# A change to a kernel

A Trainium2 kernel in raw Bass. Each change is traced through the code before it is run; then its result is given, and at the end why.

## The inputs

From the reference program:

~~~python
kernel_name = 'mk_adaln_d1_jaxref_r8_2c10f5'
~~~

The reference program's inputs, by name, type and shape:

~~~text
L0_attn_hidden_states: float32 [16, 256, 128]
L0_attn_Wq: float32 [256, 128]
L0_attn_Wk: float32 [256, 128]
L0_attn_Wv: float32 [128, 128]
L0_attn_Wo: float32 [128, 128]
L0_ffn_Ws: float32 [128, 8]
L0_ffn_bs: float32 [8]
L0_ffn_W1: float32 [8, 128, 512]
L0_ffn_b1: float32 [8, 512]
L0_ffn_W2: float32 [8, 512, 128]
L0_ffn_b2: float32 [8, 128]
L0_c: float32 [16, 128]
L0_wmod: float32 [128, 768]
~~~

## The kernel

This version passes the check below. Parts that the changes do not touch are left out, as marked.

~~~python
import concourse.bass as bass
from concourse import mybir
from contextlib import ExitStack
def adaln_block_kernel(
    nc: bass.Bass,
    x: bass.AP,
    wqk: bass.AP,
    wv: bass.AP,
    wo: bass.AP,
    ws: bass.AP,
    bs: bass.AP,
    w1: bass.AP,
    b1: bass.AP,
    w2: bass.AP,
    b2: bass.AP,
    c: bass.AP,
    wmod: bass.AP,
    out: bass.AP,
):
    fp32 = mybir.dt.float32
    bf16 = mybir.dt.bfloat16
    fp16 = mybir.dt.float16
    i32 = mybir.dt.int32
    u32 = mybir.dt.uint32
    ALU = mybir.AluOpType
    ACT = mybir.ActivationFunctionType
    AX = mybir.AxisListType
    P = 128
    NTOK, D = x.shape
    NB = c.shape[0]
    SEQ = NTOK // NB
    NT = NTOK // P
    HD = 8
    PAIRS = D // HD // 2
    FD = 16
    UT = 4
    UTOK = UT * P
    UNITS = NT // UT
    BK = 64
    NE = ws.shape[1]
    F = w1.shape[2]
    FC = F // P
    CAP = NTOK // NE
    CT = CAP // P
    EPS_LN = 1e-5
    EPS_DEN = 2e-12
    ROW = 2 * D + NE
    NC = 8
    NXG = 5
    NACT = 1024
    SHIFTS = [27, 24, 21, 18, 15, 12, 9, 6, 3, 0]
    COL0, COL3, COL1 = 0, 256, 320
    WH = 260
    W2 = 132
    rows = nc.dram_tensor("token_rows", (NTOK, ROW), fp32).ap()
    modrow = nc.dram_tensor("mod_rows", (3, NB * D), fp32).ap()
    ctx = ExitStack()
    with ctx:
        def sb(name, shape, dt):
            return ctx.enter_context(nc.sbuf_tensor(name, shape, dt))
        def sem(name):
            return ctx.enter_context(nc.semaphore(name))
        xall = sb("xall", [P, NT, D], fp32)
        b1_sb = sb("b1_sb", [P, NE, FC], fp32)
        b2_sb = sb("b2_sb", [P, NE, D], fp32)
        bs_sb = sb("bs_sb", [P, NE], fp32)
        ws_sb = sb("ws_sb", [P, NE], fp32)
        wqk_sb = sb("wqk_sb", [P, 4, P], fp32)
        wv_sb = sb("wv_sb", [P, 2, PAIRS * HD], fp32)
        wo_sb = sb("wo_sb", [P, D], fp32)
        ident = sb("ident", [P, P], fp32)
        ones_f = sb("ones_f", [P, P], fp32)
        mask = sb("mask", [P, 2, BK], fp32)
        gb_mod = sb("gb_mod", [NB, D], fp32)
        half_neg = sb("half_neg", [P, UT], fp32)
        modb = sb("modb", [P, 3, NB, D], fp32)
        ga_sb, cb_sb, sb_sb = (modb[:, n, :, :] for n in range(3))
        ca_t = sb("ca_t", [P, NB], fp32)
        sa_t = sb("sa_t", [P, NB], fp32)
        c_t = sb("c_t", [P, NB], fp32)
        stats1 = sb("stats1", [P, UT, 6], fp32)
        mom1 = [sb(f"mom1_{p}", [P, UT, 2], fp32) for p in range(2)]
        vare1 = sb("vare1", [P, UT], fp32)
        rstd1 = [sb(f"rstd1_{p}", [P, UT], fp32) for p in range(2)]
        xn1 = sb("xn1", [P, UT, D], fp32)
        h_t = sb("h_t", [P, UTOK], fp32)
        area = sb("area", [P, 4, 16, UTOK], bf16)
        area_f = area[:, :, :, :].rearrange("p a h t -> p (a h t)").bitcast(fp32)
        HALF = 2 * 16 * UTOK // 2
# ... lines 90 to 94 left out
        def small(n):
            at = taken[0]
            taken[0] += n * D
            v = area_f[0:NB, at:at + n * D]
            return v if n == 1 else v.rearrange("b (n d) -> b n d", n=n)
        c_sb, c_exp, c_den, c_sig, c_silu = (small(1) for _ in range(5))
        mod_sb, g_sign, g_mag, modout = small(6), small(2), small(2), small(4)
        iota_i = area_f[:, taken[0]:taken[0] + CT + CAP].bitcast(i32)
        own2 = area_f[:, taken[0] + CT + CAP:taken[0] + CT + CAP + P].rearrange("p (h e c) -> p h e c", h=2, e=NE)
        area_b = area[:, :, :, :].rearrange("p a h t -> p (a h t)")
        p_all = area_f[:, 0:NTOK // 2]
# ... lines 106 to 108 left out
        signs = area_b[:, 3 * NTOK:3 * NTOK + NACT]
        xg = [area_f[:, HALF + n * CT * ROW:HALF + (n + 1) * CT * ROW].rearrange("p (j r) -> p j r", j=CT)
              for n in range(NXG - 1)]
        xg.append(area_f[:, 0:CT * ROW].rearrange("p (j r) -> p j r", j=CT))
        at = HALF + (NXG - 1) * CT * ROW
        g_sb = area_f[:, at:at + FC * CAP].rearrange("p (k s) -> p k s", k=FC)
        at += FC * CAP
        x_t = [area_f[:, at + n * CAP:at + (n + 1) * CAP] for n in range(2)]
        at += 2 * CAP
        o_b = area_f[:, at:at + CT * D].rearrange("p (j d) -> p j d", j=CT)
        w1_sb = xall[:, :, :].rearrange("p t d -> p (t d)").rearrange("p (e f) -> p e f", e=NE)
        w2_sb = modb[:, 0:2, :, :].rearrange("p a b d -> p (a b d)").rearrange("p (e k d) -> p e k d", e=NE, k=FC)
        v_bd = [sb(f"v_bd{p}", [P, UTOK // BK, PAIRS, 32], fp32) for p in range(2)]
        wgt = [sb(f"wgt{p}", [P, 4, 2, WH], fp32) for p in range(2)]
# ... lines 123 to 144 left out
        y_n2 = y_n[:, :, :, :].rearrange("p g a d -> p (g a d)").rearrange("p (t d) -> p t d", t=2)
        h2_t = sb("h2_t", [P, SEQ], fp32)
        lg = sb("lg", [P, NE, NT], fp32)
        mx = sb("mx", [P, NT], fp32)
        sh = sb("sh", [P, NE, NT], fp32)
        ex = sb("ex", [P, NE, NT], fp32)
        sm = sb("sm", [P, NT], fp32)
        rsm = sb("rsm", [P, NT], fp32)
        pr = sb("pr", [P, NE, NT], fp32)
        pr_te = sb("pr_te", [P, NT, NE], fp32)
        cnt = sb("cnt", [P, 1], fp16)
        cnt_s = sb("cnt_s", [P, 1], fp16)
        reached = sb("reached", [P, NE * NC], fp32)
        steps_up = sb("steps_up", [P, 1], fp32)
        delta = sb("delta", [P, 1], i32)
        next_base = sb("next_base", [P, 2], i32)
        base = sb("base", [P, 2], i32)
        digits = sb("digits", [P, len(SHIFTS)], i32)
        part_i = sb("part_i", [P, 1], i32)
        fold = sb("fold", [P, NE * NC], fp16)
        fold_s = sb("fold_s", [P, NE * NC], fp16)
        own = sb("own", [P, NE * NC], fp32)
        sel = sb("sel", [P, NE], fp32)
        thr_sel = sb("thr_sel", [P, NE], fp32)
        blk32 = sb("blk32", [P, P], bf16)
        before32 = sb("before32", [P, P], bf16)
        upto = sb("upto", [P, P], bf16)
        after = sb("after", [P, P], bf16)
        slot = sb("slot", [P, CT], fp32)
        slot_i = sb("slot_i", [P, CAP], mybir.dt.int16)
        pick = sb("pick", [P, 2, 4, 2 * NT + 1], bf16)
        pick_t = sb("pick_t", [P, 4, P], bf16)
        n_tile = sb("n_tile", [P, 4], bf16)
        first = sb("first", [P, 4], fp32)
        begun = sb("begun", [P, 4, CAP], bf16)
        low = sb("low", [P, 2, CT, P], bf16)
        inside = sb("inside", [P, NE, CT], fp32)
        tok_i = sb("tok_i", [P, NE, CT], i32)
        idx = sb("idx", [P, NE, CT], i32)
        o_sb = [sb(f"o_sb{n}", [P, CT, D], fp32) for n in range(2)]
        ps = ctx.enter_context(nc.psum_tensor("ps", [P, 8, 512], fp32))
        B_F2, B_PV, B_FR, B_PO = 4, 5, 6, 7
        T_BANK = 0
        SLOT_BANK = [6, 0, 1, 2, 3, 7, 4, 5]
        s_x = sem("x_loaded")
        s_x1t = sem("second_unit_loaded")
        s_wa = sem("projection_weights_loaded")
        s_wb = sem("output_weights_loaded")
        s_wf = sem("ffn_weights_loaded")
        s_c = sem("cond_loaded")
        s_k0 = sem("consts_zeroed")
        s_const = sem("consts_ready")
        s_vz = sem("v_zeroed")
        s_vinit = sem("v_ones_ready")
        s_mod = [sem(f"mod_step{n}") for n in range(13)]
        s_modst = sem("mod_rows_stored")
        s_bc = sem("mod_broadcast")
        s_gbk = sem("gb_kept")
        s_gbrow = sem("gb_rows_stored")
        s_st1 = sem("ln1_stats")
        s_mo1 = sem("ln1_moments")
        s_ve1 = sem("ln1_var_eps")
        s_rs1 = sem("ln1_rstd")
        s_xn1 = sem("xn1_ready")
        s_htp = sem("h_t_psum")
        s_ht = sem("h_t_ready")
        s_qp = sem("q_psum")
        s_kp = sem("k_psum")
        s_q = sem("q_ready")
        s_k = [sem(f"k_ready{g}") for g in range(2)]
        s_hi = sem("head_index")
        s_hm = sem("head_masks")
        s_vp = sem("v_psum")
        s_v = sem("v_ready")
        s_scp = sem("scores_psum")
        s_sq = sem("squared")
        s_mk = sem("masked")
        s_pv = sem("pv_done")
        s_cs = sem("csum_ready")
# ... lines 224 to 288 left out
        s_op = sem("expert_psum")
        s_ob = sem("expert_biased")
        s_o = sem("expert_ready")
        s_sc = sem("scattered")
        NX = 3
        def wait(eng, s, v):
            if isinstance(v, int) and v <= 0:
                return
            eng.wait_ge(s, v)
        def units(eng, unit):
            unit(0, 0, True, False)
            unit(1, 1, False, False)
            with eng.Fori(0, (UNITS - 4) // 2) as it:
                for par in (0, 1):
                    unit(it * 2 + (2 + par), par, False, False)
            unit(UNITS - 2, 0, False, False)
            unit(UNITS - 1, 1, False, True)
        s_turn = sem("turn")
        def alone(eng):
            eng.sem_inc(s_turn, 1)
        block = ctx.enter_context(nc.Block())
        @block.sync
        def _(eng):
# ... lines 312 to 322 left out
            eng.dma_start(ws_sb[:, :], ws).then_inc(s_wb, 16)
            eng.dma_start(bs_sb[:, :], bs.unsqueeze(0).broadcast_to([P, NE])).then_inc(s_wb, 16)
            eng.wait_ge(s_x, 16)
            for n in range(NX - 1):
# ... lines 327 to 333 left out
            for n, t in enumerate((ga_sb, cb_sb, sb_sb)):
                eng.dma_start(t[:, :, :].rearrange("p b d -> p (b d)"),
                              modrow[n, :].unsqueeze(0).broadcast_to([P, NB * D])).then_inc(s_bc, 16)
            def store_x1(v, bb, last=False):
                if last:
                    eng.wait_ge(s_x1l, 1)
                else:
                    eng.wait_ge(s_x1, 2 * v + bb + 2)
                eng.dma_start(out[bass.ds((v * 2 + bb) * SEQ, SEQ), :].rearrange("(t p) d -> p t d", p=P),
                              x1[bb][:, :, :]).then_inc(s_x1o[bb], 16)
            def store_h2(v, bb, last=False):
                if last:
                    eng.wait_ge(s_h2l, 1)
                else:
                    eng.wait_ge(s_h2, 2 * v + bb + 1)
                eng.dma_start(rows[bass.ds((v * 2 + bb) * SEQ, SEQ), 0:D].rearrange("(t p) d -> p t d", p=P),
                              h2[bb][:, :, :]).then_inc(s_h2o[bb], 16)
            def unit(u, par, first, last):
                if not first:
                    for bb in range(2):
                        store_x1(u - 1, bb)
                        store_h2(u - 1, bb)
# ... lines 356 to 360 left out
            for e in range(NE):
                eng.dma_start(w2_sb[:, e, :, :], w2[e, :, :].rearrange("(k p) d -> p k d", p=P)).then_inc(s_wf, 16)
            eng.wait_ge(s_pte, 1)
            with nc.allow_non_contiguous_dma(reason="eight probabilities a token"):
                eng.dma_start(rows[:, 2 * D:ROW].rearrange("(t p) e -> p t e", p=P), pr_te[:, :, :]).then_inc(s_pro, 16)
        @block.gpsimd
        def _(eng):
# ... lines 368 to 386 left out
            eng.dma_start(b2_sb[:, :, :].rearrange("p e d -> p (e d)"),
                          b2.rearrange("e d -> (e d)").unsqueeze(0).broadcast_to([P, NE * D])).then_inc(s_bias, 16)
            def routing_constants():
                nc.gpsimd.memset(own2[:, :, :, :], 1.0)
# ... lines 391 to 407 left out
                nc.gpsimd.iota(part_i[:, :], pattern=[[0, 1]], base=0, channel_multiplier=1)
                nc.gpsimd.iota(iota_i[:, 0:CT], pattern=[[P, CT]], base=0, channel_multiplier=1)
                nc.gpsimd.iota(iota_i[:, CT:CT + CAP], pattern=[[1, CAP]], base=0, channel_multiplier=0).then_inc(s_ci, 1)
                eng.wait_ge(s_ci, 1)
                nc.gpsimd.affine_select(out=own2[:, :, :, :], in_=own2[:, :, :, :], compare_op=ALU.is_ge, fill=0.0,
                                        base=NC - 1, pattern=[[NE * NC, 2], [NC, NE], [0, NC]], channel_multiplier=-1)
                nc.gpsimd.affine_select(out=blk32[:, :], in_=blk32[:, :], compare_op=ALU.is_ge, fill=0.0, base=31,
                                        pattern=[[32, 4], [0, 32]], channel_multiplier=-1)
                nc.gpsimd.tensor_copy(slot[:, :], iota_i[:, 0:CT])
                nc.gpsimd.tensor_copy(slot_i[:, :], iota_i[:, CT:CT + CAP]).then_inc(s_ci, 1)
                eng.wait_ge(s_ci, 2)
                nc.gpsimd.tensor_tensor(own[:, :].rearrange("p (e c) -> p e c", e=NE), own2[:, 0, :, :], own2[:, 1, :, :],
                                        ALU.add)
                nc.gpsimd.tensor_tensor(fold[:, :], ident[:, 0:P // 2], ident[:, P // 2:P], ALU.add).then_inc(s_ci, 1)
                eng.wait_ge(s_ci, 3)
                nc.gpsimd.tensor_scalar(fold_s[:, :], fold[:, :], -0.5, None, ALU.mult)
                nc.gpsimd.affine_select(out=before32[:, :], in_=blk32[:, :], compare_op=ALU.is_gt, fill=0.0, base=0,
                                        pattern=[[1, P]], channel_multiplier=-1).then_inc(s_cb, 1)
            def rstd(n, s_mo, s_ve, s_rs, mom, vare, rs):
                cols = vare.shape[1]
                eng.wait_ge(s_mo, n + 1)
                alone(eng)
                nc.gpsimd.tensor_scalar(vare, mom[:, :, 1], EPS_LN, None, ALU.add).then_inc(s_ve, 1)
                eng.wait_ge(s_ve, n + 1)
                nc.gpsimd.tensor_tensor(rs, vare, half_neg[:, 0:cols], ALU.pow).then_inc(s_rs, 1)
            def rstd1_of(n, par):
                rstd(n, s_mo1, s_ve1, s_rs1, mom1[par], vare1[:, :], rstd1[par][:, :])
            def rstd2_of(v, bb):
                rstd(2 * v + bb, s_mo2, s_ve2, s_rs2, mom2, vare2[:, :], rstd2[:, :])
            def residual_add(v, bb):
                eng.wait_ge(s_x1o[bb], 16 * v + 16)
                eng.wait_ge(s_ga, 2 * v + bb + 1)
                t0 = v * UT + 2 * bb
                nc.gpsimd.tensor_tensor(x1[bb][:, :, :], gated[:, :, :], xall[:, bass.ds(t0, 2), :], ALU.add)\
                    .then_inc(s_x1, 1)
            def modulate2(v, bb):
                eng.wait_ge(s_h2o[bb], 16 * v + 16)
                n = 2 * v + bb
                eng.wait_ge(s_xn2, n + 1)
                b = v * 2 + bb
                nc.gpsimd.tensor_tensor(h2c[:, :, :], xn2[:, :, :],
                                        cb_sb[:, bass.ds(b, 1), :].broadcast_to([P, 2, D]), ALU.mult).then_inc(s_h2c, 1)
                eng.wait_ge(s_h2c, n + 2)
                nc.gpsimd.tensor_tensor(h2[bb][:, :, :], h2c[:, :, :],
                                        sb_sb[:, bass.ds(b, 1), :].broadcast_to([P, 2, D]), ALU.add).then_inc(s_h2, 1)
            def normalise1(u, par):
                eng.wait_ge(s_rs1, u + 1)
                wait(eng, s_htp, u)
                per_token = lambda t: t.unsqueeze(2).broadcast_to([P, UT, D])
                nc.gpsimd.tensor_tensor(xc1[:, :, :], xall[:, bass.ds(u * UT, UT), :], per_token(mom1[par][:, :, 0]),
                                        ALU.subtract).then_inc(s_xc1, 1)
                eng.wait_ge(s_xc1, u + 1)
                k = nc.gpsimd.tensor_tensor(xn1[:, :, :], xc1[:, :, :], per_token(rstd1[par][:, :]), ALU.mult)
                k.then_inc(s_xn1, 1)
            rstd1_of(0, 0)
            normalise1(0, 0)
            rstd1_of(1, 1)
            def unit(u, par, first, last):
                v = u - 1
                if not last:
                    normalise1(u + 1, 1 - par)
                if first:
                    eng.wait_ge(s_mod[9], 1)
                    nc.gpsimd.tensor_copy(gb_mod[:, :], modout[:, 3, :]).then_inc(s_gbk, 1)
                    routing_constants()
                    eng.wait_ge(s_bc, 48)
                    eng.wait_ge(s_x, 16 * NX)
                if not first:
                    residual_add(v, 0)
                    rstd2_of(v, 0)
                    residual_add(v, 1)
                    modulate2(v, 0)
                    rstd2_of(v, 1)
                    modulate2(v, 1)
                if not (isinstance(u, int) and u >= UNITS - 2):
                    rstd1_of(u + 2, par)
            units(eng, unit)
            v = UNITS - 1
            residual_add(v, 0)
            rstd2_of(v, 0)
            modulate2(v, 0)
            rstd2_of(v, 1)
            eng.wait_ge(s_gbk, 1)
            eng.dma_start(rows[:, D:2 * D].rearrange("(b n) d -> b n d", b=NB),
                          gb_mod[:, :].unsqueeze(1).broadcast_to([NB, SEQ, D])).then_inc(s_gbrow, 16)
            def gather(e, j0=0, j1=CT):
                if j0 == 0:
                    eng.wait_ge(s_idx, e + 1)
                    if e >= NXG:
                        eng.wait_ge(s_o, e - NXG + 1)
                for j in range(j0, j1):
                    eng.indirect_dma_start(out=xg[e % NXG][:, j, :], out_offset=None, in_=rows[:, :],
                                           in_offset=bass.IndirectOffsetOnAxis(ap=idx[:, e, j:j + 1].bitcast(u32), axis=0))\
                       .then_inc(s_xg[e % NXG], 16)
            def scatter(e):
                eng.wait_ge(s_o, e + 1)
                if e:
                    eng.wait_ge(s_sc, 16 * CT * e)
                for j in range(CT):
                    eng.indirect_dma_start(out=out[:, :],
                                           out_offset=bass.IndirectOffsetOnAxis(ap=idx[:, e, j:j + 1].bitcast(u32), axis=0),
                                           in_=o_sb[e % 2][:, j, :], in_offset=None, compute_op=ALU.add)\
                       .then_inc(s_sc, 16)
            for bb in range(2):
                eng.wait_ge(s_x1o[bb], 16 * UNITS + 16)
                eng.wait_ge(s_h2o[bb], 16 * UNITS + 16)
            eng.wait_ge(s_gbrow, 16)
            eng.wait_ge(s_pro, 16)
            for e in range(NXG):
                gather(e)
            scatter(0)
            gather(5, 0, 2)
            scatter(1)
            gather(5, 2, 4)
            scatter(2)
            gather(6, 0, 2)
            scatter(3)
            gather(6, 2, 4)
            scatter(4)
            gather(7, 0, 2)
            scatter(5)
            gather(7, 2, 4)
            scatter(6)
            scatter(7)
            eng.wait_ge(s_sc, 16 * CT * NE)
        @block.scalar
        def _(eng):
            eng.wait_ge(s_c, 16)
            nc.scalar.activation(c_exp[:, :], c_sb[:, :], ACT.Exp, scale=-1.0).then_inc(s_mod[0], 1)
            eng.wait_ge(s_const, 1)
            for p in range(2):
                k = nc.scalar.activation(v_bd[p][:, :, :, :].rearrange("p j r d -> p (j r d)")
                                         .rearrange("p (a b) -> p a b", b=P),
                                         ones_f[:, :].unsqueeze(1).broadcast_to([P, 16, P]), ACT.Copy, scale=0.0)
            k.then_inc(s_vz, 1)
            def q_copy(u, g, par):
                eng.wait_ge(s_qp, 2 * u + g + 1)
                nc.scalar.activation(q_sb[par][g], ps[:, B_FR if g else B_F2, :], ACT.Copy).then_inc(s_q, 1)
            def k_copy(u, par):
                eng.wait_ge(s_kp, 2 * u + 1)
                eng.wait_ge(s_hm, 3)
                src = ps[:, B_FR, :].rearrange("p (b k) -> p b k", k=BK)
                for h in range(2):
                    k = nc.scalar.activation(k_bd[par][0][:, :, h, :], src, ACT.Copy, scale=head_m[:, h:h + 1])
                k.then_inc(s_k[0], 1)
            def modulate1(u):
                eng.wait_ge(s_htp, u + 1)
                for bb in range(2):
                    b = u * 2 + bb
                    k = nc.scalar.activation(h_t[:, bb * SEQ:(bb + 1) * SEQ], ps[:, B_FR, bb * SEQ:(bb + 1) * SEQ],
                                             ACT.Identity, scale=ca_t[:, bass.ds(b, 1)], bias=sa_t[:, bass.ds(b, 1)])
                k.then_inc(s_ht, 1)
            def v_copies(u, par):
                eng.wait_ge(s_vp, u + 1)
                for rows_of, at in ((slice(BK, P), HD + 1), (slice(0, BK), 0)):
                    k = nc.scalar.activation(v_bd[par][rows_of, :, :, at:at + HD].rearrange("p j r d -> p (j r) d"),
                                             ps[rows_of, B_F2, :].rearrange("p (a d) -> p a d", d=HD), ACT.Copy)
                k.then_inc(s_v, 1)
            def square(u, qd, bb, half):
                eng.wait_ge(s_scp, 6 * u + 3 * qd + bb + 2)
                wait(eng, s_pv, 4 * u + 2 * qd + bb - 1)
                k = nc.scalar.activation(wgt[bb][:, 2 * half:2 * half + 2, :, 0:256],
                                         ps[:, 2 * half:2 * half + 2, :].rearrange("p c (a q) -> p c a q", a=2),
                                         ACT.Square, scale=0.25, bias=1.0)
                if half:
                    k.then_inc(s_sq, 1)
            def square2(u, qd):
                eng.wait_ge(s_scp, 6 * u + 3 * qd + 1)
                wait(eng, s_pv, 4 * u + 2 * qd - 2)
                nc.scalar.activation(wgt2[qd][:, :, :, 0:2 * BK],
                                     ps[:, 0:4, 0:4 * BK].rearrange("p c (b q) -> p c b q", b=2),
                                     ACT.Square, scale=0.25, bias=1.0).then_inc(s_sq, 1)
            def h2_copy(v, bb, bank=B_PO):
                eng.wait_ge(s_h2p, 2 * v + bb + 1)
                nc.scalar.activation(h2_t[:, :], ps[:, bank, 0:SEQ], ACT.Copy).then_inc(s_h2t, 1)
# ... lines 583 to 620 left out
            nc.scalar.activation(pr_rep[:, NT // 2:NT, :, :],
                                 pr[:, :, NT // 2:NT].rearrange("p e t -> p t e").unsqueeze(3)
                                 .broadcast_to([P, NT // 2, NE, NC]), ACT.Copy).then_inc(s_rep[1], 1)
            nc.scalar.activation(pr_te[:, :, :].rearrange("p t e -> p e t"), pr[:, :, :], ACT.Copy).then_inc(s_pte, 1)
            for n in range(2, 4):
# ... lines 626 to 645 left out
        def _(eng):
            eng.sem_inc(s_lg, 1)
            eng.wait_ge(s_mod[0], 1)
            nc.vector.tensor_scalar(c_den[:, :], c_exp[:, :], 1.0, None, ALU.add).then_inc(s_mod[1], 1)
            eng.wait_ge(s_mod[1], 1)
            nc.vector.reciprocal(c_sig[:, :], c_den[:, :]).then_inc(s_mod[2], 1)
            eng.wait_ge(s_mod[2], 1)
            nc.vector.tensor_tensor(c_silu[:, :], c_sb[:, :], c_sig[:, :], ALU.mult).then_inc(s_mod[3], 1)
            def moments1(n, par):
                wait(eng, s_mo1, n)
                for t in range(UT):
                    k = nc.vector.bn_stats(stats1[:, t, :],
                                           xall[:, bass.ds(n * UT + t, 1), :].rearrange("p o d -> p (o d)"))
                k.then_inc(s_st1, 1)
                eng.wait_ge(s_st1, n + 1)
                wait(eng, s_xn1, n - 1)
                alone(eng)
                for t in range(UT):
                    k = nc.vector.bn_aggr(mom1[par][:, t, :], stats1[:, t, :])
                k.then_inc(s_mo1, 1)
            def k_copy(u, par):
                eng.wait_ge(s_kp, 2 * u + 2)
                eng.wait_ge(s_hm, 3)
                src = ps[:, B_F2, :].rearrange("p (b k) -> p b k", k=BK)
                for h in range(2):
                    k = nc.vector.tensor_scalar(k_bd[par][1][:, :, h, :], src, head_m[:, h:h + 1], None, ALU.mult)
                k.then_inc(s_k[1], 1)
            def mask_first(u, qd, bb):
                eng.wait_ge(s_sq, 6 * u + 3 * qd + bb + 2)
                w = wgt[bb]
                m2 = mask[:, :, :].rearrange("p a q -> p (a q)").unsqueeze(1).broadcast_to([P, 4, 2 * BK])
                m1 = mask[:, 0:1, :].broadcast_to([P, 4, BK])
                d = w[:, :, 1, 0:2 * BK]
                nc.vector.scalar_tensor_tensor(d, d, 1.0, m2, ALU.add, ALU.mult)
                d = w[:, :, 0, 0:BK]
                nc.vector.scalar_tensor_tensor(d, d, 1.0, m1, ALU.add, ALU.mult).then_inc(s_mk, 1)
            def mask_2(u, qd):
                eng.wait_ge(s_sq, 6 * u + 3 * qd + 1)
                d = wgt2[qd][:, :, :, 0:BK].rearrange("p c b q -> p (c b) q")
                nc.vector.scalar_tensor_tensor(d, d, 1.0, mask[:, 0:1, :].broadcast_to([P, 8, BK]), ALU.add, ALU.mult)\
                    .then_inc(s_mk, 1)
            def y_out(Q, bb, qd):
                eng.wait_ge(s_pv, Q + 1)
                nc.vector.tensor_scalar(csum[:, 1:4], ps[:, B_PV, SEQ:SEQ + 3], csum[:, 0:1], None, ALU.add).then_inc(s_cs, 1)
                eng.wait_ge(s_cs, Q + 1)
                nc.vector.tensor_tensor(y_t[bb][:, :, qd, :].rearrange("p (i s) k -> p i s k", s=2),
                                        ps[:, B_PV, 0:SEQ].rearrange("p (i s k) -> p i s k", s=2, k=32),
                                        csum[:, :].unsqueeze(2).unsqueeze(3).broadcast_to([P, 4, 2, 32]), ALU.add)\
                    .then_inc(s_yt, 1)
# ... lines 695 to 709 left out
            def gate(v, bb, bank=B_PO):
                eng.wait_ge(s_at, 2 * v + bb + 1)
                eng.wait_ge(s_x1, 2 * v + bb + 1)
                nc.vector.tensor_tensor(gated[:, :, :], ps[:, bank, SEQ:2 * SEQ].rearrange("p (t d) -> p t d", t=2),
                                        ga_sb[:, bass.ds(v * 2 + bb, 1), :].broadcast_to([P, 2, D]), ALU.mult)\
                    .then_inc(s_ga, 1)
# ... lines 716 to 729 left out
            def normalise2(v, bb):
                n = 2 * v + bb
                eng.wait_ge(s_rs2, n + 1)
                eng.wait_ge(s_h2c, n + 1)
                for t in range(2):
                    k = nc.vector.tensor_scalar(xn2[:, t, :], x1[bb][:, t, :], mom2[:, t, 0:1], rstd2[:, t:t + 1],
                                                ALU.subtract, ALU.mult)
                k.then_inc(s_xn2, 1)
            def last_residual(v):
                eng.wait_ge(s_x1o[1], 16 * v + 16)
                eng.wait_ge(s_ga, 2 * v + 2)
                nc.vector.tensor_tensor(x1[1][:, :, :], gated[:, :, :], xall[:, v * UT + 2:v * UT + 4, :], ALU.add)\
                    .then_inc(s_x1l, 1)
            def last_modulate(v):
                b = 2 * v + 1
                eng.wait_ge(s_h2o[1], 16 * v + 16)
                eng.wait_ge(s_xn2, 2 * v + 2)
                nc.vector.tensor_tensor(y_n2, xn2[:, :, :], cb_sb[:, b:b + 1, :].broadcast_to([P, 2, D]), ALU.mult)\
                    .then_inc(s_h2cl, 1)
                eng.wait_ge(s_h2cl, 1)
                nc.vector.tensor_tensor(h2[1][:, :, :], y_n2, sb_sb[:, b:b + 1, :].broadcast_to([P, 2, D]), ALU.add)\
                    .then_inc(s_h2l, 1)
            def logits(v, bb, bank=B_PO):
                eng.wait_ge(s_lgp, 2 * v + bb + 1)
                nc.vector.tensor_tensor(lg[:, :, bass.ds(v * UT + 2 * bb, 2)],
                                        ps[:, bank, SEQ:SEQ + 2 * NE].rearrange("p (t e) -> p e t", t=2),
                                        bs_sb[:, :].unsqueeze(2).broadcast_to([P, NE, 2]), ALU.add).then_inc(s_lg, 1)
            eng.wait_ge(s_hi, 1)
            nc.vector.tensor_scalar(head_odd[:, :], head_i[:, :], FD, None, ALU.bitwise_and).then_inc(s_hm, 1)
            eng.wait_ge(s_hm, 1)
            nc.vector.tensor_scalar(head_m[:, 1:2], head_odd[:, :], 1.0 / FD, None, ALU.mult).then_inc(s_hm, 1)
            eng.wait_ge(s_hm, 2)
            nc.vector.tensor_scalar(head_m[:, 0:1], head_m[:, 1:2], -1.0, 1.0, ALU.mult, ALU.add).then_inc(s_hm, 1)
            nc.vector.tensor_scalar(row_i[:, :], head_i[:, :], 31, None, ALU.bitwise_and).then_inc(s_hm, 1)
            eng.wait_ge(s_hm, 4)
            nc.vector.tensor_scalar(eps_at[:, 0:1], row_i[:, :], HD, EPS_DEN, ALU.is_equal, ALU.mult)
            nc.vector.tensor_scalar(eps_at[:, 1:2], row_i[:, :], 2 * HD + 1, EPS_DEN, ALU.is_equal, ALU.mult).then_inc(s_hm, 1)
            eng.wait_ge(s_hm, 5)
            nc.vector.tensor_tensor(csum[:, 0:1], eps_at[:, 0:1], eps_at[:, 1:2], ALU.add).then_inc(s_hm, 1)
            eng.wait_ge(s_mod[4], 1)
            nc.vector.tensor_copy(c_t[:, :], ps[:, 0, 0:NB]).then_inc(s_mod[5], 1)
# ... lines 771 to 785 left out
            def mod_rows():
# ... lines 787 to 792 left out
                nc.vector.tensor_scalar(g_sign[:, :, :], g, 0.0, 2.0, ALU.is_ge, ALU.mult)
                nc.vector.scalar_tensor_tensor(g_mag[:, :, :], g, -1.0, g, ALU.mult, ALU.max).then_inc(s_mod[8], 1)
                eng.wait_ge(s_mod[8], 1)
                nc.vector.tensor_scalar(g_mag[:, :, :], g_mag[:, :, :], 0.25, None, ALU.max).then_inc(s_mod[8], 1)
                eng.wait_ge(s_mod[8], 2)
                nc.vector.scalar_tensor_tensor(modout[:, 0:4:3, :], g_sign[:, :, :], 1.0, g_mag[:, :, :],
# ... lines 799 to 863 left out
            def link(ins):
                done[0] += 1
                ins.then_inc(s_r, 1)
                eng.wait_ge(s_r, done[0])
# ... lines 868 to 871 left out
            eng.wait_ge(s_ex, 1)
            link(nc.vector.tensor_reduce(sm[:, :], ex[:, :, :].rearrange("p e t -> p t e"), AX.X, ALU.add))
            link(nc.vector.reciprocal(rsm[:, :], sm[:, :]))
            nc.vector.tensor_tensor(pr[:, :, :], ex[:, :, :], rsm[:, :].unsqueeze(1).broadcast_to([P, NE, NT]),
                                    ALU.mult).then_inc(s_pr, 1)
            eng.wait_ge(s_bs, 1)
            nc.vector.memset(base[:, 0:1], 0)
            nc.vector.tensor_copy(base[:, 1:2], digits[:, 0:1]).then_inc(s_bs, 1)
            eng.wait_ge(s_pr, 1)
            nc.vector.tensor_copy(pr_rep[:, 0:NT // 2, :, :],
                                  pr[:, :, 0:NT // 2].rearrange("p e t -> p t e").unsqueeze(3)
                                  .broadcast_to([P, NT // 2, NE, NC])).then_inc(s_rep[0], 1)
            for n in range(2):
                eng.wait_ge(s_ptp, n + 1)
                nc.vector.tensor_scalar(p_odd[:, 512 * n:512 * n + 512].bitcast(i32), ps[:, n, :].bitcast(i32), 1, None,
                                        ALU.bitwise_or).then_inc(s_podd, 1)
            eng.wait_ge(s_pall, 2)
            for n, shift in enumerate(SHIFTS):
# ... lines 890 to 894 left out
                with nc.allow_low_precision(reason="whole numbers up to 2048 are exact in float16"):
                    nc.vector.tensor_scalar(hits[:, c0:], p_all[:, c0:], base[:, 1:2].bitcast(fp32), 0.0, ALU.is_ge, ALU.add,
                                            accum_out=cnt[:, :]).then_inc(s_cnt, 1)
                summed = shift >= 9
                if summed:
                    nc.vector.tensor_scalar(next_base[:, 0:1], base[:, 0:1], -2.0 ** shift, None, ALU.add)
                    nc.vector.scalar_tensor_tensor(next_base[:, 1:2], base[:, 0:1], -2.0 ** shift,
                                                   digits[:, n + 1:n + 2], ALU.add, ALU.add).then_inc(s_nb, 1)
                elif not last:
                    nc.vector.tensor_copy(next_base[:, 0:1], base[:, 0:1])
                    nc.vector.tensor_tensor(next_base[:, 1:2], base[:, 0:1], digits[:, n + 1:n + 2], ALU.bitwise_or)
                eng.wait_ge(s_tot, n + 1)
                nc.vector.scalar_tensor_tensor(reached[:, :], ps[:, 4, 0:NE * NC], float(CAP if last else CAP - NACT),
                                               own[:, :], ALU.is_ge, ALU.mult, accum_out=steps_up[:, :])                    .then_inc(s_rch, 1)
                eng.wait_ge(s_rch, n + 1)
                if summed:
                    eng.wait_ge(s_nb, n + 1)
                    nc.vector.scalar_tensor_tensor(base[:, :], steps_up[:, :].broadcast_to([P, 2]), 2.0 ** shift,
                                                   next_base[:, :], ALU.mult, ALU.add).then_inc(s_bs, 1)
                    continue
                nc.vector.tensor_scalar(delta[:, :], steps_up[:, :], -1.0, 2.0 ** shift, ALU.add, ALU.mult)\
                    .then_inc(s_dl, 1)
                eng.wait_ge(s_dl, n - sum(t >= 9 for t in SHIFTS) + 1)
                if last:
                    nc.vector.tensor_tensor(base[:, 0:1], base[:, 0:1], delta[:, :], ALU.bitwise_or).then_inc(s_bs, 1)
                else:
                    nc.vector.tensor_tensor(base[:, :], next_base[:, :], delta[:, :].broadcast_to([P, 2]),
                                            ALU.bitwise_or).then_inc(s_bs, 1)
            eng.wait_ge(s_bs, len(SHIFTS) + 2)
            nc.vector.tensor_scalar(thr_sel[:, :], sel[:, :], base[:, 0:1].bitcast(fp32), None, ALU.mult)\
                .then_inc(s_ts, 1)
            eng.wait_ge(s_thp, 1)
            for h in range(2):
                thr_b = ps[:, 4, 64 + 4 * h:68 + 4 * h].unsqueeze(2).broadcast_to([P, 4, NT])
                nc.vector.tensor_tensor(pick[:, h, :, 1:NT + 1], pr[:, 4 * h:4 * h + 4, :], thr_b, ALU.is_gt)
                k = nc.vector.tensor_tensor(pick[:, h, :, NT + 1:2 * NT + 1], pr[:, 4 * h:4 * h + 4, :], thr_b, ALU.is_equal)
            k.then_inc(s_pick, 1)
            eng.wait_ge(s_ptk, 1)
            nc.vector.tensor_copy(n_tile[:, :], ps[:, 2, P - 1:512:P]).then_inc(s_nt, 1)
            eng.wait_ge(s_fp, 1)
            nc.vector.tensor_copy(first[:, :], ps[:, 3, 0:4]).then_inc(s_first, 1)
            eng.wait_ge(s_first, 1)
            for h in range(2):
                for a in range(2):
                    g = 2 * a + h
                    k = nc.vector.tensor_scalar(begun[:, g, :], slot_i[:, :], first[:, g:g + 1], None, ALU.is_ge)
                k.then_inc(s_beg, 1)
            def count_inside(e):
                eng.wait_ge(s_sl, e // 4 + 1)
                for j in range(CT):
                    k = nc.vector.tensor_scalar(low[:, e % 2, j, 0:P - 1], ps[:, SLOT_BANK[e], j * P:(j + 1) * P - 1],
                                                slot[:, j:j + 1], -float(P), ALU.is_le, ALU.add,
                                                accum_out=inside[:, e, j:j + 1])
                k.then_inc(s_in, 1)
            count_inside(0)
            for e in range(NE):
                eng.wait_ge(s_in, e + 1)
                nc.vector.scalar_tensor_tensor(tok_i[:, e, :], ps[:, SLOT_BANK[e], P - 1:512:P], float(P),
                                               inside[:, e, :], ALU.mult, ALU.add).then_inc(s_tok, 1)
                if 0 < e < NE - 1:
                    count_inside(e + 1)
                eng.wait_ge(s_tok, e + 1)
                nc.vector.tensor_scalar(idx[:, e, :], tok_i[:, e, :], NTOK - 1, None, ALU.bitwise_and).then_inc(s_idx, 1)
                if e == 0:
                    count_inside(1)
            def x_copy(e):
                eng.wait_ge(s_xtp, e + 1)
                nc.vector.tensor_copy(x_t[e % 2], ps[:, 6 + e % 2, :]).then_inc(s_xt, 1)
            eng.wait_ge(s_bias, 32)
            x_copy(0)
            for e in range(NE):
                if e + 1 < NXG + 1:
                    x_copy(e + 1)
                eng.wait_ge(s_op, e + 1)
                if e:
                    eng.wait_ge(s_o, e)
                nc.vector.tensor_tensor(o_b[:, :, :], ps[:, 4 + e % 2, :].rearrange("p (j d) -> p j d", j=CT),
                                        b2_sb[:, e:e + 1, :].broadcast_to([P, CT, D]), ALU.add).then_inc(s_ob, 1)
                eng.wait_ge(s_ob, e + 1)
                if e >= 2:
                    eng.wait_ge(s_sc, 16 * CT * (e - 1))
                g = xg[e % NXG]
                for j in range(CT):
                    k = nc.vector.scalar_tensor_tensor(o_sb[e % 2][:, j, :], o_b[:, j, :],
                                                       g[:, j, 2 * D + e:2 * D + e + 1], g[:, j, D:2 * D],
                                                       ALU.mult, ALU.mult)
                k.then_inc(s_o, 1)
                if NXG <= e < NE - 1:
                    x_copy(e + 1)
        @block.tensor
        def _(eng):
            mm = nc.tensor.matmul
            tr = nc.tensor.transpose
            def to_h_t(u):
                eng.wait_ge(s_xn1, u + 1)
                wait(eng, s_q, 2 * u)
                for t in range(UT):
                    k = tr(ps[:, B_FR, t * P:(t + 1) * P], xn1[:, t, :], ident[:, :])
                k.then_inc(s_htp, 1)
            def project_q(u, g):
                eng.wait_ge(s_ht, u + 1)
                if g:
                    eng.wait_ge(s_k[0], u + 1)
                else:
                    wait(eng, s_k[1], u)
                mm(ps[:, B_FR if g else B_F2, :], wqk_sb[:, 2 * g, :], h_t[:, :], start=True, stop=True)\
                    .then_inc(s_qp, 1)
            def project_k(u, g):
                eng.wait_ge(s_ht, u + 1)
                if g:
                    eng.wait_ge(s_v, u + 1)
                mm(ps[:, B_F2 if g else B_FR, :], wqk_sb[:, 2 * g + 1, :], h_t[:, :], start=True, stop=True)\
                    .then_inc(s_kp, 1)
            def project_v(u):
                eng.wait_ge(s_q, 2 * u + 1)
                for j in range(UTOK // BK):
                    for hh in range(2):
                        k = mm(ps[BK * hh:BK * hh + BK, B_F2, j * BK:(j + 1) * BK], h_t[:, j * BK:(j + 1) * BK],
                               wv_sb[:, hh, :], start=True, stop=True)
                k.then_inc(s_vp, 1)
            def score(par, qd, bb, key, cc, col):
                t0 = bb * SEQ
                r = slice(2 * FD * cc, 2 * FD * cc + 2 * FD)
                return mm(ps[:, cc, col:col + SEQ - key * BK],
                          k_bd[par][qd][r, 4 * bb + key, :, :].rearrange("p a k -> p (a k)"),
                          q_sb[par][qd][r, t0 + key * BK:t0 + SEQ], start=True, stop=True)
            def scores(u, par, qd, bb):
                wait(eng, s_sq, 6 * u + 3 * qd + bb + 1)
                for key, col in ((0, COL0), (1, COL1), (3, COL3)):
                    for cc in range(4):
                        k = score(par, qd, bb, key, cc, col)
                k.then_inc(s_scp, 1)
            def scores_2(u, par, qd):
                eng.wait_ge(s_q, 2 * u + qd + 1)
                eng.wait_ge(s_k[qd], u + 1)
                wait(eng, s_sq, 6 * u + 3 * qd)
                for bb in range(2):
                    for cc in range(4):
                        k = score(par, qd, bb, 2, cc, 2 * BK * bb)
                k.then_inc(s_scp, 1)
            def weighted(u, par, qd, bb):
                wait(eng, s_yt, 4 * u + 2 * qd + bb)
                eng.wait_ge(s_v, u + 1)
                eng.wait_ge(s_mk, 6 * u + 3 * qd + bb + 2)
                blocks = [wgt[bb][:, :, 0, 0:SEQ + 3], wgt[bb][:, :, 1, BK:SEQ + 3],
                          wgt2[qd][:, :, bb, 0:2 * BK + 3], wgt[bb][:, :, 1, 0:BK]]
                for j in range(4):
                    for cc in range(4):
                        k = mm(ps[32 * cc:32 * cc + 32, B_PV, j * BK:SEQ + (3 if j < 3 else 0)],
                               v_bd[par][:, 4 * bb + j, 4 * qd + cc, :], blocks[j][:, cc, :],
                               start=(j == 0), stop=(j == 3), skip_group_check=True)
                k.then_inc(s_pv, 1)
            def project_out(v, bb, bank=B_PO):
                eng.wait_ge(s_yd, 2 * v + bb + 1)
                if bb == 0:
                    eng.wait_ge(s_lg, 2 * v + 1)
                elif bank == B_PO:
                    eng.wait_ge(s_ga, 2 * v + 1)
                for t in range(2):
                    k = mm(ps[:, bank, SEQ + t * P:SEQ + (t + 1) * P], y_d[bb][:, t * P:(t + 1) * P], wo_sb[:, :],
                           start=True, stop=True)
                k.then_inc(s_at, 1)
            def to_h2_t(v, bb, last=False):
                if last and bb:
                    eng.wait_ge(s_h2l, 1)
                else:
                    eng.wait_ge(s_h2, 2 * v + bb + 1)
                eng.wait_ge(s_ga, 2 * v + (1 if last and bb == 0 else 2))
                if bb and not last:
                    eng.wait_ge(s_lg, 2 * v + 2)
                bank = T_BANK if last and bb else B_PO
                for t in range(2):
                    k = tr(ps[:, bank, t * P:(t + 1) * P], h2[bb][:, t, :], ident[:, :])
                k.then_inc(s_h2p, 1)
            def route(v, bb, bank=B_PO):
                eng.wait_ge(s_h2t, 2 * v + bb + 1)
                for t in range(2):
                    k = mm(ps[:, bank, SEQ + t * NE:SEQ + (t + 1) * NE], h2_t[:, t * P:(t + 1) * P], ws_sb[:, :],
                           start=True, stop=True)
                k.then_inc(s_lgp, 1)
# ... lines 1075 to 1079 left out
            mm(ps[:, 0, NB:2 * NB], wmod_sb[:, D:2 * D], c_t[:, :], start=True, stop=True)
            mm(ps[:, 0, 2 * NB:3 * NB], wmod_sb[:, 0:D], c_t[:, :], start=True, stop=True).then_inc(s_mod[6], 1)
            eng.wait_ge(s_wa, 32)
            to_h_t(0)
# ... lines 1084 to 1087 left out
            def unit(u, par, first, last):
# ... lines 1089 to 1093 left out
                if first:
                    mm(ps[0:NB, B_PO, :], c_t[:, :], wmod_sb[:, 0:512], start=True, stop=True)
                    mm(ps[0:NB, B_PV, 0:256], c_t[:, :], wmod_sb[:, 512:768], start=True, stop=True).then_inc(s_mod[12], 1)
                if later:
                    to_h2_t(v - 1, 1)
# ... lines 1099 to 1150 left out
            for n in range(len(SHIFTS)):
                last = n == len(SHIFTS) - 1
                if not last:
                    eng.wait_ge(s_cns, n + 1)
                    mm(ps[:, 4, 0:NE * NC], cnt_s[:, 0:1].broadcast_to([P, P]), fold_s[:, :], start=True, stop=False)
                eng.wait_ge(s_cnt, n + 1)
                mm(ps[:, 4, 0:NE * NC], cnt[:, 0:1].broadcast_to([P, P]), fold[:, :], start=last, stop=True)                    .then_inc(s_tot, 1)
            eng.wait_ge(s_ts, 1)
            mm(ps[:, 4, 64:64 + NE], ones_f[:, :], thr_sel[:, :], start=True, stop=True).then_inc(s_thp, 1)
            eng.wait_ge(s_pick, 1)
            for h in range(2):
                for a in range(2):
                    for q in range(4):
                        at = ps[32 * q:32 * q + 32, 2, (2 * a + h) * P:(2 * a + h + 1) * P]
                        mm(at, pick[:, h, q, 1 + 32 * a:33 + 32 * a], upto[:, :], start=True, stop=False)
                        k = mm(at, pick[:, h, q, 32 * a:32 + 32 * a], after[:, :], start=False, stop=True)
            k.then_inc(s_ptk, 1)
            eng.wait_ge(s_nt, 1)
            mm(ps[:, 3, 0:4], before32[:, :], n_tile[:, :], start=True, stop=False, skip_group_check=True)
            mm(ps[:, 3, 2:4], blk32[:, :], n_tile[:, 0:2], start=False, stop=True, skip_group_check=True).then_inc(s_fp, 1)
            eng.wait_ge(s_pkt, 1)
            for h in range(2):
                eng.wait_ge(s_beg, h + 1)
                for j in range(CT):
                    for a in range(2):
                        for q in range(4):
                            g = 2 * a + h
                            k = mm(ps[:, SLOT_BANK[4 * h + q], j * P:(j + 1) * P],
                                   begun[32 * q:32 * q + 32, g, j * P:(j + 1) * P],
                                   pick_t[32 * q:32 * q + 32, g, :], start=(a == 0), stop=(a == 1))
                k.then_inc(s_sl, 1)
            eng.wait_ge(s_wf, 16 * (1 + NE))
            def to_x_t(e):
                eng.wait_ge(s_xg[e % NXG], 16 * CT * (e // NXG + 1))
                if e == 1:
                    eng.wait_ge(s_idx, 6)
                if e >= 2:
                    eng.wait_ge(s_xt, e - 1)
                for j in range(CT):
                    k = tr(ps[:, 6 + e % 2, j * P:(j + 1) * P], xg[e % NXG][:, j, 0:D], ident[:, :])
                k.then_inc(s_xtp, 1)
            to_x_t(0)
            for e in range(NE):
                eng.wait_ge(s_xt, e + 1)
                for k in range(FC):
                    if e:
                        eng.wait_ge(s_g, FC * (e - 1) + k + 1)
                    else:
                        eng.wait_ge(s_idx, k + 2)
                    mm(ps[:, k, :], w1_sb[:, e, k * P:(k + 1) * P], x_t[e % 2], start=True, stop=True).then_inc(s_h1, 1)
                if e + 1 < NXG + 1:
                    to_x_t(e + 1)
                eng.wait_ge(s_g, FC * e + FC)
                if e < 2:
                    eng.wait_ge(s_idx, 7 + e)
                if e >= 2:
                    eng.wait_ge(s_ob, e - 1)
                for j in range(CT):
                    for k in range(FC):
                        last = mm(ps[:, 4 + e % 2, j * P:(j + 1) * P], g_sb[:, k, j * P:(j + 1) * P], w2_sb[:, e, k, :],
                                  start=(k == 0), stop=(k == FC - 1))
                last.then_inc(s_op, 1)
                if NXG <= e < NE - 1:
                    to_x_t(e + 1)
def kernel(L0_attn_hidden_states, L0_attn_Wq, L0_attn_Wk, L0_attn_Wv, L0_attn_Wo, L0_ffn_Ws, L0_ffn_bs, L0_ffn_W1,
           L0_ffn_b1, L0_ffn_W2, L0_ffn_b2, L0_c, L0_wmod):
    import numpy as np
    import concourse.bacc as bacc
    from concourse import mybir as _mybir
    from concourse.bass_utils import run_bass_kernel_spmd
    a = np.asarray
    nb, seq, d = L0_attn_hidden_states.shape
    heads, fd, hd, p = 16, 16, 8, 128
    feat = lambda w: a(w).reshape(2, 1, p, d).transpose(3, 0, 1, 2)
    wqk = np.concatenate([feat(L0_attn_Wq), feat(L0_attn_Wk)], axis=2).reshape(d, 4 * p)
    wv = a(L0_attn_Wv).reshape(heads // 2, 2, hd, d).transpose(3, 1, 0, 2).reshape(d, d)
    wo = a(L0_attn_Wo).T.reshape(2, 4, 2 * hd, d).transpose(1, 0, 2, 3).reshape(d, d)
    ne, _, f = L0_ffn_W1.shape
    b1 = a(L0_ffn_b1).reshape(ne, f // p, p).transpose(2, 0, 1).reshape(p, ne * (f // p))
    ins = {
        "x": a(L0_attn_hidden_states).reshape(nb * seq, d), "wqk": wqk, "wv": wv, "wo": wo,
        "ws": a(L0_ffn_Ws), "bs": a(L0_ffn_bs), "w1": a(L0_ffn_W1), "b1": b1, "w2": a(L0_ffn_W2), "b2": a(L0_ffn_b2),
        "c": a(L0_c), "wmod": a(L0_wmod),
    }
    nc = bacc.Bacc("TRN2", target_bir_lowering=False, num_devices=1)
    arrays, args = {}, []
    for name, v in ins.items():
        v = np.ascontiguousarray(v)
        arrays[f"in_{name}"] = v
        args.append(nc.dram_tensor(f"in_{name}", v.shape, _mybir.dt.from_np(v.dtype), kind="ExternalInput").ap())
    args.append(nc.dram_tensor("out_y", (nb * seq, d), _mybir.dt.float32, kind="ExternalOutput").ap())
    adaln_block_kernel(nc, *args)
    r = run_bass_kernel_spmd(nc, [arrays], core_ids=[0])
    return r.results[0]["out_y"].reshape(nb, seq, d)
~~~

## The check

Each version is built for the chip and then run in the instruction-level simulator with its race detector on. The run must end, and the outputs must be finite and agree with the reference within bounds. A version can fail by a data race, a semaphore race, a deadlock, NaN or inf, wrong values, a read of memory that it has not written, or a refusal by the build. The simulator fills memory that was never written with NaN and refuses most reads of bytes that still belong to an earlier tile. The race detector takes semaphore waits and drains, with what follows from them, as order. Queue order serves between TensorE's matmuls and transposes, except in the row-tile case below; on another engine it does not order a compute instruction's write after an earlier compute instruction's read, whatever the distance. It also counts as data races, when nothing orders them, two engines on one PSUM bank and 32-partition quadrant, reads included; two matmuls from different row tiles of one tiling mode into one bank and quadrant; and two Pool instructions in which different Q7 cores both read or both write the same 16 partitions, the cores being counted from each operand's start partition. A wait on an engine's compute instruction covers its earlier compute instructions. Most reads of SBUF or PSUM bytes last written under another tensor's name are refused, padding included.

## Change 1, to the kernel above

~~~diff
--- before.py
+++ after.py
@@ -47,6 +47,7 @@
     ROW = 2 * D + NE
     NC = 8
     NXG = 5
+    NOB = 3
     NACT = 1024
     SHIFTS = [27, 24, 21, 18, 15, 12, 9, 6, 3, 0]
     COL0, COL3, COL1 = 0, 256, 320
@@ -181,7 +182,7 @@
         inside = sb("inside", [P, NE, CT], fp32)
         tok_i = sb("tok_i", [P, NE, CT], i32)
         idx = sb("idx", [P, NE, CT], i32)
-        o_sb = [sb(f"o_sb{n}", [P, CT, D], fp32) for n in range(2)]
+        o_sb = [sb(f"o_sb{n}", [P, CT, D], fp32) for n in range(NOB)]
         ps = ctx.enter_context(nc.psum_tensor("ps", [P, 8, 512], fp32))
         B_F2, B_PV, B_FR, B_PO = 4, 5, 6, 7
         T_BANK = 0
@@ -494,19 +495,19 @@
                 if j0 == 0:
                     eng.wait_ge(s_idx, e + 1)
                     if e >= NXG:
-                        eng.wait_ge(s_o, e - NXG + 1)
+                        eng.wait_ge(s_o, CT * (e - NXG + 1))
                 for j in range(j0, j1):
                     eng.indirect_dma_start(out=xg[e % NXG][:, j, :], out_offset=None, in_=rows[:, :],
                                            in_offset=bass.IndirectOffsetOnAxis(ap=idx[:, e, j:j + 1].bitcast(u32), axis=0))\
                        .then_inc(s_xg[e % NXG], 16)
             def scatter(e):
-                eng.wait_ge(s_o, e + 1)
                 if e:
                     eng.wait_ge(s_sc, 16 * CT * e)
                 for j in range(CT):
+                    eng.wait_ge(s_o, CT * e + j + 1)
                     eng.indirect_dma_start(out=out[:, :],
                                            out_offset=bass.IndirectOffsetOnAxis(ap=idx[:, e, j:j + 1].bitcast(u32), axis=0),
-                                           in_=o_sb[e % 2][:, j, :], in_offset=None, compute_op=ALU.add)\
+                                           in_=o_sb[e % NOB][:, j, :], in_offset=None, compute_op=ALU.add)\
                        .then_inc(s_sc, 16)
             for bb in range(2):
                 eng.wait_ge(s_x1o[bb], 16 * UNITS + 16)
@@ -965,20 +966,20 @@
             for e in range(NE):
                 if e + 1 < NXG + 1:
                     x_copy(e + 1)
-                eng.wait_ge(s_op, e + 1)
-                if e:
-                    eng.wait_ge(s_o, e)
-                nc.vector.tensor_tensor(o_b[:, :, :], ps[:, 4 + e % 2, :].rearrange("p (j d) -> p j d", j=CT),
-                                        b2_sb[:, e:e + 1, :].broadcast_to([P, CT, D]), ALU.add).then_inc(s_ob, 1)
-                eng.wait_ge(s_ob, e + 1)
-                if e >= 2:
-                    eng.wait_ge(s_sc, 16 * CT * (e - 1))
+                if e >= NOB:
+                    eng.wait_ge(s_sc, 16 * CT * (e - NOB + 1))
                 g = xg[e % NXG]
                 for j in range(CT):
-                    k = nc.vector.scalar_tensor_tensor(o_sb[e % 2][:, j, :], o_b[:, j, :],
-                                                       g[:, j, 2 * D + e:2 * D + e + 1], g[:, j, D:2 * D],
-                                                       ALU.mult, ALU.mult)
-                k.then_inc(s_o, 1)
+                    n = CT * e + j
+                    eng.wait_ge(s_op, n + 1)
+                    if e:
+                        eng.wait_ge(s_o, n - CT + 1)
+                    nc.vector.tensor_tensor(o_b[:, j, :], ps[:, 4 + j % 2, j * P:(j + 1) * P], b2_sb[:, e, :], ALU.add)\
+                        .then_inc(s_ob, 1)
+                    eng.wait_ge(s_ob, n + 1)
+                    nc.vector.scalar_tensor_tensor(o_sb[e % NOB][:, j, :], o_b[:, j, :],
+                                                   g[:, j, 2 * D + e:2 * D + e + 1], g[:, j, D:2 * D],
+                                                   ALU.mult, ALU.mult).then_inc(s_o, 1)
                 if NXG <= e < NE - 1:
                     x_copy(e + 1)
         @block.tensor
@@ -1203,13 +1204,13 @@
                 eng.wait_ge(s_g, FC * e + FC)
                 if e < 2:
                     eng.wait_ge(s_idx, 7 + e)
-                if e >= 2:
-                    eng.wait_ge(s_ob, e - 1)
                 for j in range(CT):
+                    if CT * e + j >= 2:
+                        eng.wait_ge(s_ob, CT * e + j - 1)
                     for k in range(FC):
-                        last = mm(ps[:, 4 + e % 2, j * P:(j + 1) * P], g_sb[:, k, j * P:(j + 1) * P], w2_sb[:, e, k, :],
+                        last = mm(ps[:, 4 + j % 2, j * P:(j + 1) * P], g_sb[:, k, j * P:(j + 1) * P], w2_sb[:, e, k, :],
                                   start=(k == 0), stop=(k == FC - 1))
-                last.then_inc(s_op, 1)
+                    last.then_inc(s_op, 1)
                 if NXG <= e < NE - 1:
                     to_x_t(e + 1)
 def kernel(L0_attn_hidden_states, L0_attn_Wq, L0_attn_Wk, L0_attn_Wv, L0_attn_Wo, L0_ffn_Ws, L0_ffn_bs, L0_ffn_W1,
~~~

### Trace

1. The diff, hunk by hunk.
 - `NOB = 3` is new.
 - `o_sb` grows from two to three buffers of [128, CT, D].
 - `gather`: the `s_o` threshold becomes `CT * (e - NXG + 1)`.
 - `scatter`: one `s_o` wait per piece, `CT * e + j + 1`; source `o_sb[e % NOB]`.
 - Vector, expert loop: bias add and gating go piece by piece; PSUM bank `4 + j % 2`; `s_op`, `s_ob`, `s_o` count pieces; the `s_sc` wait becomes `16 * CT * (e - NOB + 1)` from e = 3.
 - TensorE: output matmuls into bank `4 + j % 2`, an `s_ob` wait per piece, `s_op` per piece.

2. Sizes. `own` has NE*NC = 64 columns and `fold` is 64 wide, so NE = 8. A bank holds CT*P = 512 columns, so CT = 4 and CAP = 512. `w2_sb` over two parts of `modb` gives FC = 4 with NB = 16, D = 128. Pieces are n = 4e + j, 0 to 31.

3. Do the TensorE and Vector instructions meet on bank 4 or 5? TensorE, piece n >= 2, runs `eng.wait_ge(s_ob, CT * e + j - 1)`. n = 2 (bank 4) needs s_ob 1: add 0, the reader of bank 4, is complete. n = 3 (bank 5) needs 2: add 1. n = 4 (e = 1, bank 4) needs 3: add 2. n = 31 needs 30: add 29. Always n - 2, the previous piece of the same bank. In the other direction, add n waits for `s_op` n + 1. While it reads one bank, TensorE can at most write n + 1 in the other. Closed.

4. Pieces 0 and 1 have no `s_ob` wait, and piece 1 of expert 0 is now the first writer of bank 5. `SLOT_BANK[7]` is 5. Expert 0 waits only `s_idx` 7, while `tok_i[:, 7, :]` reads bank 5 later than the seventh `s_idx` increment. Is that read unordered with the matmul? TensorE passed `eng.wait_ge(s_xt, e + 1)` with e = 0 earlier. The first `s_xt` increment comes from `x_copy(0)`, which Vector issues after the whole index loop. In that loop Vector executes `eng.wait_ge(s_tok, e + 1)` with e = 7, so the read has completed before `x_copy(0)` is issued. The same chain covers bank 4 and `count_inside(7)`. The suspicion is closed by `s_xt`.

5. Does `start=(k == 0)` in a shared bank damage another group? The Trainium skill's PSUM page says that a first matmul clears the bits of the whole bank over the quadrants, not the data. Each piece's four matmuls run consecutively, and piece n + 2 starts only after piece n has been read. No two groups are open in one bank. Values are unchanged.

6. `o_b` slot j: add n rewrites what gating n - 4 read. Vector waits `s_o` n - 3, that is gatings 0 to n - 4 complete. For n = 4 it is 1; for n = 31 it is 28. Gating n reads after `s_ob` n + 1. Expert 0 writes `o_b` first; it is the same area region, and `s_op` 1 still follows expert 0's hidden layer, with Vector's earlier scans of that area behind it. Closed.

7. `o_sb` slots. e = 3 overwrites slot 0 after s_sc 64: scatter 0 complete. e = 5 needs 192: scatters 0 to 2, slot 2. e = 7 needs 320: scatters 0 to 4, slot 1, whose last user was expert 4. Can another scatter's increments fill the count? `scatter(e)` first waits `s_sc` 64e, so scatters do not overlap, and 64(e - 2) means that scatter e - 3 has landed in full. Each piece waits `s_o` 4e + j + 1, which is gating n itself. Concurrent Vector writes go to another j or another slot.

8. `gather(5)` into `xg[0]`: `s_o` 4 means all four gatings of expert 0, whose `s_op` waits follow TensorE's `to_x_t(0)`. `gather(7)` needs 12, expert 2. Gating reads the gathered `g[:, j, ...]` under `s_op`, whose TensorE producer waited for the full `s_xg`. Closed.

9. Deadlock. Vector at e = 3 needs scatter 0; Pool reaches it after gathers 0 to 4, which need only indices. `x_copy(5)`, at the start of e = 4, needs gather 5, behind scatters 0 and 1, whose gatings (`s_o` up to 8) are done. e = 5 needs scatter 2, with `s_o` 12. `x_copy(6)` after e = 5 needs `gather(6, 2, 4)`, behind scatter 3, `s_o` 16. `x_copy(7)` after e = 6 sits behind scatter 5, `s_o` 24. e = 7 needs scatter 4. TensorE's piece 4e + 2 needs add 4e; before that add, Vector needs `x_copy(e + 1)`, and up to e = 4 TensorE issues `to_x_t(e + 1)` before its output matmuls. For e >= 5 both come after the expert. No cycle.

10. Left-out users. ScalarE's writes of `g_sb` are in unprinted lines; they could wait on `s_op`. If so the wait would be looser, but expert e + 1's hidden matmuls are issued after expert e's output matmuls, and the tensor engine page has matmuls completing in program order, so an `s_h1` wait covers the reads of `g_sb`. All printed users of `s_op`, `s_ob`, `s_o` have been rescaled.

11. Operands. `b2_sb[:, e, :]` and the PSUM slice are [128, 128]; the add has one PSUM input. The gating's SBUF inputs start at partition 0. Only DMA and Vector touch `o_sb`, and no Pool PSUM access appears. `low`, `slot_i` and the rest are untouched.

12. Space. One more buffer costs 4 * 128 * 4 = 2048 bytes a partition. Printed large tensors include `area` 65536, `modb` 24576, `xall` 16384, `wgt` 16640, `v_bd` 16384. `x1`, `h2` and others are declared in left-out lines, so the total cannot be formed against the roughly 208 KiB usable. The heavy reuse of `area` suggests limited slack, but no printed line shows an overflow.

13. Forecast. No fault follows from the printed lines; the remaining doubt is the 2 KiB of space. The riskiest new access is expert 0's piece 1 in bank 5 after only `s_idx` 7, and `eng.wait_ge(s_xt, e + 1)` closes it. A pass is expected.

Verdict before the run: it passes the check (chance of passing: 83 in 100).

### Result

The version passed the check. It also gave the right result on a Trainium2 chip.

## Why change 1 passed

A near version failed with a data race:

~~~text
PsumBankConflict: PSUM bank conflict (core 0): DVE READ(ps) and the earlier PE WRITE(ps) both use PSUM bank 4, partitions 0-31, and nothing orders them: the earlier instruction is PE instruction #1477 and engine DVE is only synchronized with PE instructions through #1467.
Prior Instruction I-4169 :  PE Matmult out=[dt.float32@ps_set+2432:[[4096, 128], [1, 128]]] in=[dt.float32@modb_set+128:[[6144, 128], [1, 128]], dt.float32@area_set+13312:[[16384, 128], [1, 128]]] start_tensor_calc=False stop_tensor_calc=False tile_size=(128, 128) tile_position=(0, 0) 
[cut]
~~~

From that version to this one (the hunks that bear on the fault; 4 others are left out):

~~~diff
--- before.py
+++ after.py
@@ -974,8 +975,8 @@
                     if e:
                         eng.wait_ge(s_o, n - CT + 1)
-                    nc.vector.tensor_tensor(o_b[:, j, :], ps[:, 4 + e % 2, j * P:(j + 1) * P], b2_sb[:, e, :], ALU.add)\
+                    nc.vector.tensor_tensor(o_b[:, j, :], ps[:, 4 + j % 2, j * P:(j + 1) * P], b2_sb[:, e, :], ALU.add)\
                         .then_inc(s_ob, 1)
                     eng.wait_ge(s_ob, n + 1)
-                    nc.vector.scalar_tensor_tensor(o_sb[e % 2][:, j, :], o_b[:, j, :],
+                    nc.vector.scalar_tensor_tensor(o_sb[e % NOB][:, j, :], o_b[:, j, :],
                                                    g[:, j, 2 * D + e:2 * D + e + 1], g[:, j, D:2 * D],
                                                    ALU.mult, ALU.mult).then_inc(s_o, 1)
@@ -1204,9 +1205,9 @@
                 if e < 2:
                     eng.wait_ge(s_idx, 7 + e)
-                if e >= 2:
-                    eng.wait_ge(s_ob, CT * (e - 1))
                 for j in range(CT):
+                    if CT * e + j >= 2:
+                        eng.wait_ge(s_ob, CT * e + j - 1)
                     for k in range(FC):
-                        last = mm(ps[:, 4 + e % 2, j * P:(j + 1) * P], g_sb[:, k, j * P:(j + 1) * P], w2_sb[:, e, k, :],
+                        last = mm(ps[:, 4 + j % 2, j * P:(j + 1) * P], g_sb[:, k, j * P:(j + 1) * P], w2_sb[:, e, k, :],
                                   start=(k == 0), stop=(k == FC - 1))
                     last.then_inc(s_op, 1)
~~~

The place most likely to break is the bias add, which now starts after one piece, while TensorE goes on with the same expert. The near version kept `ps[:, 4 + e % 2, ...]`, so all four pieces of an expert shared a bank.

Its message fits this. With 512 columns a bank, offset 2432 is bank 4, column 384: piece j = 3. `modb` offset 128 is expert 0, k = 1, so PE #1477 is expert 0's piece 3, second matmul. Counting four a piece, #1467 is the last matmul of piece 0. The DVE reader, not printed in full, is likely the first add, released by `eng.wait_ge(s_op, n + 1)` with n = 0. Columns differ, but the bank and quadrant are the same; the check's text and the PSUM page both make that a conflict.

Two edits close it. `4 + j % 2` puts consecutive pieces in different banks, and `eng.wait_ge(s_ob, CT * e + j - 1)` holds piece n until add n - 2, the last reader of that bank, is complete. While add n reads, TensorE can reach at most piece n + 1, in the other bank. `NOB = 3` serves the output buffers and does not bear on this conflict.

The trace in hindsight. The forecast was right. Step 3 decided it: s_ob 1 for piece 2, 2 for piece 3, 30 for piece 31, each the add two pieces back, recounted as correct. Step 4's `s_xt` chain for the earlier bank-5 read also holds. Step 6's remark on earlier scans of the area and step 10's remarks on `g_sb` rested partly on left-out lines. Step 12 could not total the space; the result settles that the extra 2048 bytes a partition fit.

To carry over. When a semaphore is split so that a reader starts on part of a PSUM bank, check whether TensorE still writes other columns of that bank. Alternate banks piece by piece, and make each piece wait for the last reader of its bank.
